# A change to a kernel

A Trainium2 kernel in Tile. Each change is traced through the code before it is run; then its result is given, and at the end why.

## The inputs

From the reference program:

~~~python
kernel_name = 'mk_prb_d1_jaxref_r4_01d94d'
~~~

The reference program's inputs, by name, type and shape:

~~~text
L0_attn_x: float32 [2, 2048, 256]
L0_attn_Wq: float32 [256, 256]
L0_attn_bq: float32 [256]
L0_attn_Wk: float32 [256, 256]
L0_attn_bk: float32 [256]
L0_attn_Wv: float32 [256, 256]
L0_attn_bv: float32 [256]
L0_attn_Wu: float32 [256, 256]
L0_attn_bu: float32 [256]
L0_attn_Wo: float32 [256, 256]
L0_attn_bo: float32 [256]
L0_attn_scale: float32 [256]
L0_ffn_Wg: float32 [8, 256]
L0_ffn_ln_scale: float32 [8, 256]
L0_ffn_ln_bias: float32 [8, 256]
L0_ffn_W1: float32 [8, 256, 64]
L0_ffn_b1: float32 [8, 64]
L0_ffn_W2: float32 [8, 64, 256]
L0_ffn_b2: float32 [8, 256]
~~~

## The kernel

This version passes the check below. Lines that stand in the diff are not repeated here, as marked.

~~~python
from contextlib import ExitStack
import concourse.bass as bass
import concourse.tile as tile
from concourse import mybir
from concourse.bass import ts
from concourse.masks import make_identity
from concourse._compat import with_exitstack
F32 = mybir.dt.float32
F32R = mybir.dt.float32r
BF16 = mybir.dt.bfloat16
I32 = mybir.dt.int32
AF = mybir.ActivationFunctionType
ALU = mybir.AluOpType
AX = mybir.AxisListType
PSUM = bass.MemoryType.PSUM
DRAM = bass.MemoryType.DRAM
P = 128
E = 256
HD = 32
NX = 8
HX = 64
NB, S = 2, 2048
N = NB * S
CG = 4
G = CG * P
NG = N // G
# ... lines 27 to 32 stand in the diff
def tile_linear_attention_and_experts(
    ctx: ExitStack,
    tc: tile.TileContext,
    x: bass.AP,
    wqku: bass.AP,
    wvg: bass.AP,
    wo: bass.AP,
    w1: bass.AP,
    w2: bass.AP,
    cols: bass.AP,
    bvg: bass.AP,
    b2: bass.AP,
    bo: bass.AP,
    out: bass.AP,
):
    nc = tc.nc
# ... lines 49 to 54 stand in the diff
    wqku_l = const.tile([P, 2, 3 * E], F32R, tag="wqku_l", name="wqku_l")
    wvg_h = const.tile([P, 2, E + NX], F32R, tag="wvg_h", name="wvg_h")
    wvg_l = const.tile([P, 2, E + NX], F32R, tag="wvg_l", name="wvg_l")
    wo_h = const.tile([P, 2, E], F32R, tag="wo_h", name="wo_h")
    wo_l = const.tile([P, 2, E], F32R, tag="wo_l", name="wo_l")
    cols_s = const.tile([P, 8], F32, tag="cols", name="cols_s")
    bvg_s = const.tile([P, E + NX], F32, tag="bvg", name="bvg_s")
    p1 = ctx.enter_context(tc.tile_pool(name="p1", bufs=1))
    pb = ctx.enter_context(tc.tile_pool(name="pb", bufs=21))
    p2 = ctx.enter_context(tc.tile_pool(name="p2", bufs=2))
    ps_sc = ctx.enter_context(tc.tile_pool(name="ps_sc", bufs=4, space=PSUM))
    ps_mm = ctx.enter_context(tc.tile_pool(name="ps_mm", bufs=4, space=PSUM))
    def mm(name):
        return ps_mm.tile([P, 512], F32, tag="mm", name=name)
    def big(shape, name):
        return pb.tile(shape, F32, tag="big", name=name)
    def load_x(g):
        t = p2.tile([P, CG, E], F32, tag="xs", name=f"xs{g}", bufs=2)
        nc.sync.dma_start(t, xv[g])
        return t
    first_x = load_x(0)
    ident = const.tile([P, P], F32, tag="ident", name="ident")
    make_identity(nc, ident)
    neg_half = const.tile([P, CG], F32, tag="neg_half", name="neg_half")
    nc.gpsimd.memset(neg_half, -0.5)
    half = const.tile([P, CG], F32, tag="half", name="half")
    nc.gpsimd.memset(half, 0.5)
    nc.scalar.dma_start(cols_s, cols)
    with ExitStack() as st:
        stage = st.enter_context(tc.tile_pool(name="stage", bufs=1))
        for w, h, l, n, name in (
            (wqku, wqku_h, wqku_l, 3 * E, "wqku"),
            (wvg, wvg_h, wvg_l, E + NX, "wvg"),
            (wo, wo_h, wo_l, E, "wo"),
        ):
            t = stage.tile([P, 2, n], F32, tag=name, name=f"{name}_s")
            wv = w.rearrange("(k p) m -> p k m", p=P)
            for m in (1, 0, 2) if n == 3 * E else (0,):
                r = slice(m * E, (m + 1) * E) if n == 3 * E else slice(0, n)
                nc.scalar.dma_start(t[:, :, r], wv[:, :, r])
                nc.scalar.copy(h[:, :, r], t[:, :, r])
                nc.vector.tensor_tensor(
                    l[:, :, r], t[:, :, r], h[:, :, r].bitcast(F32), ALU.subtract
                )
# ... lines 99 to 120 stand in the diff
        allow_small_or_imprecise_dtypes=True,
    )
    scale4 = const.tile([P, 2], F32, tag="scale4", name="scale4")
    nc.vector.tensor_scalar(scale4, cols_s[:, 6:8], 0.25, None, ALU.mult)
    oh = const.tile([P, NC, NX], BF16, tag="oh", name="oh")
    def split(src, h, l, copy=None):
        nc.scalar.copy(h, src)
        nc.vector.tensor_tensor(l, src, h.bitcast(F32), ALU.subtract)
    def project(xh, xl, w, f, name):
        pp = mm(f"pp_{name}")
        c = slice(w * E + f * P, w * E + (f + 1) * P)
        for k in range(2):
            nc.tensor.matmul(pp, wqku_h[:, k, c], xh[:, k, :], start=(k == 0), stop=False)
            nc.tensor.matmul(pp, wqku_h[:, k, c], xl[:, k, :], start=False, stop=False)
            nc.tensor.matmul(pp, wqku_l[:, k, c], xh[:, k, :], start=False, stop=(k == 1))
        xb = p2.tile([P, G], F32, tag="xb", name=f"xb_{name}")
        b = cols_s[:, 2 * w + f : 2 * w + f + 1]
        nc.scalar.activation(xb, pp, AF.Identity, bias=b, scale=1.0)
# ... lines 139 to 150 stand in the diff
            nc.vector.bn_aggr(mv[:, c, :], stats[:, c, :])
        nc.vector.tensor_scalar(ve, mv[:, :, 1], LN_EPS, None, ALU.add)
        nc.gpsimd.tensor_tensor(rstd, ve, neg_half, ALU.pow)
        for c in range(CG):
            nc.vector.tensor_scalar(
# ... lines 156 to 168 stand in the diff
            for f in range(2):
                name = f"{g}_{w}{f}"
                xb, th = project(xh, xl, w, f, name)
                ex = p2.tile([P, G], F32, tag="ex", name=f"ex_{name}")
# ... lines 173 to 178 stand in the diff
        for c in range(CG):
            pv = mm(f"pv{g}_{c}")
            o = pv[:, : E + NX]
            for k in range(2):
                h, l = xh[:, k, ts(c, P)], xl[:, k, ts(c, P)]
                nc.tensor.matmul(o, h, wvg_h[:, k, :], start=(k == 0), stop=False)
# ... lines 185 to 190 stand in the diff
        lg = vb[:, :, E:]
# ... lines 192 to 197 stand in the diff
        )
# ... lines 199 to 251 stand in the diff
            ]
            for c in range(CG):
                for h in range(4):
                    r = slice(h * HD, (h + 1) * HD)
                    nc.tensor.matmul(
                        psc[h][:, c, :], kT[r, f, ts(c, P)], qT[r, f, ts(c, P)],
                        start=True, stop=True,
                    )
# ... lines 260 to 267 stand in the diff
                if before[c] is not None:
                    nc.tensor.matmul(
                        po[:, ts(c, P)], before[c][:, f, :], qT[:, f, ts(c, P)],
                        start=first, stop=False, skip_group_check=True,
                    )
                    first = False
            for h in range(4):
                for c in range(CG):
                    nc.tensor.matmul(
                        po[h * HD : (h + 1) * HD, ts(c, P)],
                        v2[:, c, f * P + h * HD : f * P + (h + 1) * HD],
                        sT[h][:, c, :],
# ... lines 280 to 290 stand in the diff
            nc.tensor.matmul(
                pss[:, c : c + 1], sq[:, 0, ts(c, P)], ones, start=True, stop=True
            )
        ms = p2.tile([P, CG], F32, tag="ms", name=f"ms{g}")
        rms = p2.tile([P, CG], F32, tag="rms", name=f"rms{g}")
        rinv = p2.tile([P, CG], F32, tag="rinv", name=f"rinv{g}")
        nc.vector.tensor_scalar(ms, pss[:, :CG], 0.25 / E, None, ALU.mult)
# ... lines 298 to 305 stand in the diff
                o = py[:, ts(c, E)]
                for f in range(2):
                    r = ts(2 * h + c, P)
                    nc.tensor.matmul(o, gh[:, f, r], wo_h[:, f, :], start=(f == 0), stop=False)
                    nc.tensor.matmul(o, gh[:, f, r], wo_l[:, f, :], start=False, stop=False)
                    nc.tensor.matmul(o, gl[:, f, r], wo_h[:, f, :], start=False, stop=(f == 1))
# ... lines 312 to 326 stand in the diff
        for j in range(3):
            nc.sync.dma_start(full[ts(j, NX), :], b2)
        nc.sync.dma_start(bo_b, bo.to_broadcast([3 * NX, E]))
        nc.vector.tensor_tensor(full, full, bo_b, ALU.add)
        part = [pe.tile([3 * NX, E], BF16, tag=f"bp_{j}", name=f"bp_{j}", bufs=1) for j in range(3)]
        own = pe.tile([3 * NX, 3], F32, tag="bp_own", name="bp_own", bufs=1)
        nc.gpsimd.memset(own, 1.0)
        nc.gpsimd.affine_select(
            out=own, in_=own, compare_op=ALU.is_ge, fill=0.0,
            base=0, pattern=[[-NX, 3]], channel_multiplier=1,
        )
        nc.gpsimd.affine_select(
            out=own, in_=own, compare_op=ALU.is_ge, fill=0.0,
            base=NX - 1, pattern=[[NX, 3]], channel_multiplier=-1,
        )
        for j in range(3):
            nc.vector.tensor_copy(part[j], full)
            if j < 2:
                nc.vector.tensor_tensor(full, full, part[j], ALU.subtract)
        nc.vector.tensor_scalar(b2_p, part[0], own[:, 0:1], None, ALU.mult)
        for j in (1, 2):
            nc.vector.scalar_tensor_tensor(
                b2_p, part[j], own[:, j : j + 1], b2_p, ALU.mult, ALU.add
            )
# ... lines 351 to 381 stand in the diff
        c1, c2 = f32([P, NX], "c1"), f32([P, NX], "c2")
        nc.vector.tensor_copy(c1, nb)
        s = 1
        while s < NX:
            nc.vector.tensor_tensor(c2[:, s:], c1[:, s:], c1[:, :-s], ALU.add)
            nc.vector.tensor_copy(c2[:, :s], c1[:, :s])
            c1, c2 = c2, c1
            s *= 2
# ... lines 390 to 415 stand in the diff
        )
        row = f32([P, 1], "row")
        nc.gpsimd.iota(
            row, pattern=[[0, 1]], base=0, channel_multiplier=1,
            allow_small_or_imprecise_dtypes=True,
# ... lines 421 to 440 stand in the diff
        nc.vector.tensor_copy(rows, pid[:, BLK : 2 * BLK])
        nc.vector.scalar_tensor_tensor(
            ids_i, pid[:, :BLK], float(P), rows, ALU.mult, ALU.add
        )
        past = f32([3 * NX, BLK, NX], "past")
        nc.vector.tensor_tensor(
            past, iop[: 3 * NX, :BLK].unsqueeze(2).to_broadcast([3 * NX, BLK, NX]),
            c1[: 3 * NX, :].unsqueeze(1).to_broadcast([3 * NX, BLK, NX]), ALU.is_ge,
        )
        eb = f32([3 * NX, BLK], "eb")
        nc.vector.tensor_reduce(eb, past, AX.X, ALU.add)
        nc.vector.tensor_scalar(eb, eb, float(NX - 1), None, ALU.min)
        nc.vector.tensor_copy(eb_i, eb[0:1, :])
        own_i = pe.tile([3 * NX, 1], I32, tag="r_own", name="r_own", bufs=1)
        nc.gpsimd.iota(own_i, pattern=[[0, 1]], base=0, channel_multiplier=1)
        nc.vector.tensor_scalar(own_i, own_i, NX - 1, None, ALU.bitwise_and)
# ... lines 457 to 532 stand in the diff
            nc.gpsimd.indirect_dma_start(
                ey[:, c, :], None, eo,
                bass.IndirectOffsetOnAxis(ap=slot_i[:, n : n + 1], axis=0),
# ... lines 536 to 568 stand in the diff
    L0_ffn_ln_scale, L0_ffn_ln_bias, L0_ffn_W1, L0_ffn_b1, L0_ffn_W2, L0_ffn_b2,
):
    import numpy as np
    import concourse.bacc as bacc
    from concourse.bass_utils import run_bass_kernel_spmd
    def a(v):
        return np.asarray(v)
    def columns(v):
        return a(v).reshape(-1, P).T
    def halves(v):
        return v.reshape(NX, 2, P, -1).transpose(0, 2, 1, 3).reshape(NX, P, -1)
    bv = a(L0_attn_bv)
    ins = {
        "x": a(L0_attn_x).reshape(N, E),
        "wqku": np.concatenate([a(L0_attn_Wq).T, a(L0_attn_Wk).T, a(L0_attn_Wu).T], 1),
# ... lines 584 to 592 stand in the diff
        "bvg": np.concatenate([bv, np.zeros(NX, bv.dtype)])[None, :],
        "b2": a(L0_ffn_b2),
        "bo": a(L0_attn_bo)[None, :],
    }
    nc = bacc.Bacc("TRN2", target_bir_lowering=False, num_devices=1)
    arrays, args = {}, []
    for name, v in ins.items():
        v = np.ascontiguousarray(v)
        arrays[f"in_{name}"] = v
        args.append(
            nc.dram_tensor(f"in_{name}", v.shape, mybir.dt.from_np(v.dtype), kind="ExternalInput").ap()
        )
    args.append(nc.dram_tensor("out", (N, E), F32, kind="ExternalOutput").ap())
    with tile.TileContext(nc) as tc:
        tile_linear_attention_and_experts(tc, *args)
    r = run_bass_kernel_spmd(nc, [arrays], core_ids=[0])
    return r.results[0]["out"].reshape(NB, S, E)
~~~

## The check

Each version is built for the chip and then run in the instruction-level simulator with its race detector on. The run must end, and the outputs must be finite and agree with the reference within bounds. A version can fail by a data race, a semaphore race, a deadlock, NaN or inf, wrong values, a read of memory that it has not written, or a refusal by the build. The simulator fills memory that was never written with NaN and refuses most reads of bytes that still belong to an earlier tile. Tile gives a tile its slot at its first write; tiles of one tag take their slots in the order in which the code first writes them, while other ready work may be reordered; a deadlock over slots is found when the kernel is built. The race detector takes semaphore waits and drains, with what follows from them, as order. Queue order serves between TensorE's matmuls and transposes, except in the row-tile case below; on another engine it does not order a compute instruction's write after an earlier compute instruction's read, whatever the distance. It also counts as data races, when nothing orders them, two engines on one PSUM bank and 32-partition quadrant, reads included; two matmuls from different row tiles of one tiling mode into one bank and quadrant; and two Pool instructions in which different Q7 cores both read or both write the same 16 partitions, the cores being counted from each operand's start partition. A wait on an engine's compute instruction covers its earlier compute instructions. Most reads of SBUF or PSUM bytes last written under another tensor's name are refused, padding included.

## Change 1, to the kernel above

~~~diff
--- before.py
+++ after.py
@@ -27,6 +27,10 @@
 NC = N // P
 GB = S // G
 BLK = (N + NX * (P - 1)) // P
+XB = 1
+WB = 4
+GBF = 6
+PRE = 4
 LN_EPS = 1e-5
 RMS_EPS = 1e-8
 @with_exitstack
@@ -49,6 +53,8 @@
     const = ctx.enter_context(tc.tile_pool(name="const", bufs=1))
     dram = ctx.enter_context(tc.tile_pool(name="dram", bufs=1, space=DRAM))
     eo = dram.tile([BLK * P, E], F32, tag="eo", name="eo")
+    xn = dram.tile([N, E], F32, tag="xn", name="xn")
+    w2_p = dram.tile([NX, P, E], F32R, tag="w2_p", name="w2_p")
     xv = x.rearrange("(g c p) e -> g p c e", c=CG, p=P)
     ov = out.rearrange("(g c p) e -> g p c e", c=CG, p=P)
     wqku_h = const.tile([P, 2, 3 * E], F32R, tag="wqku_h", name="wqku_h")
@@ -99,22 +105,35 @@
         nc.scalar.dma_start(bvg_s, bvg.to_broadcast([P, E + NX]))
     ones = const.tile([P, 1], F32, tag="ones", name="ones")
     nc.gpsimd.memset(ones, 1.0)
-    causal = const.tile([P, CG, P], F32, tag="causal", name="causal")
+    causal = const.tile([P, P], F32, tag="causal", name="causal")
     nc.gpsimd.memset(causal, 1.0)
     nc.gpsimd.affine_select(
         out=causal, in_=causal, compare_op=ALU.is_ge, fill=0.0,
-        base=0, pattern=[[0, CG], [1, P]], channel_multiplier=-1,
+        base=0, pattern=[[1, P]], channel_multiplier=-1,
     )
-    bmask = const.tile([P, 4, 4, HD], F32, tag="bmask", name="bmask")
-    nc.gpsimd.memset(bmask, 1.0)
+    states = [const.tile([P, 2, P], F32, tag=f"state{i}", name=f"state{i}") for i in range(8)]
+    for t in states:
+        nc.gpsimd.memset(t, 0.0)
+    up = const.tile([P, P], BF16, tag="up", name="up")
+    nc.gpsimd.memset(up, 1.0)
     nc.gpsimd.affine_select(
-        out=bmask, in_=bmask, compare_op=ALU.is_ge, fill=0.0,
-        base=0, pattern=[[0, 4], [-HD, 4], [0, HD]], channel_multiplier=1,
+        out=up, in_=up, compare_op=ALU.is_gt, fill=0.0,
+        base=0, pattern=[[1, P]], channel_multiplier=-1,
     )
-    nc.gpsimd.affine_select(
-        out=bmask, in_=bmask, compare_op=ALU.is_ge, fill=0.0,
-        base=HD - 1, pattern=[[0, 4], [HD, 4], [0, HD]], channel_multiplier=-1,
+    oneb = const.tile([P, P], BF16, tag="oneb", name="oneb")
+    nc.gpsimd.memset(oneb, 1.0)
+    iop = const.tile([P, P], F32, tag="iop", name="iop")
+    nc.gpsimd.iota(
+        iop, pattern=[[1, P]], base=0, channel_multiplier=0,
+        allow_small_or_imprecise_dtypes=True,
     )
+    chosen = const.tile([P, NX], F32, tag="chosen", name="chosen")
+    nc.gpsimd.memset(chosen, 0.0)
+    chosen_b = const.tile([P, NX], BF16, tag="chosen_b", name="chosen_b")
+    nc.gpsimd.memset(chosen_b, 0.0)
+    place = const.tile([P, NC], F32, tag="place", name="place")
+    place0 = const.tile([P, NC], F32, tag="place0", name="place0")
+    isp = const.tile([P, NC, P], BF16, tag="isp", name="isp")
     rank8 = const.tile([P, CG, NX], F32, tag="rank8", name="rank8")
     nc.gpsimd.iota(
         rank8, pattern=[[0, CG], [-1, NX]], base=NX, channel_multiplier=0,
@@ -139,12 +158,15 @@
         th = p2.tile([P, G], F32, tag="th", name=f"th_{name}")
         nc.scalar.activation(th, xb, AF.Tanh, scale=0.5)
         return xb, th
-    def tokens(g):
+    ln = {}
+    def norm(g):
         xs = first_x if g == 0 else load_x(g)
         stats = p2.tile([P, CG, 6], F32, tag="stats", name=f"stats{g}")
         mv = p2.tile([P, CG, 2], F32, tag="mv", name=f"mv{g}")
         ve = p2.tile([P, CG], F32, tag="ve", name=f"ve{g}")
+        ve2 = p2.tile([P, CG], F32, tag="ve2", name=f"ve2_{g}")
         rstd = p2.tile([P, CG], F32, tag="rstd", name=f"rstd{g}")
+        r2 = p2.tile([P, CG], F32, tag="r2", name=f"r2_{g}")
         for c in range(CG):
             nc.vector.bn_stats(stats[:, c, :], xs[:, c, :])
         for c in range(CG):
@@ -156,13 +178,27 @@
                 xs[:, c, :], xs[:, c, :], mv[:, c, 0:1], rstd[:, c : c + 1],
                 ALU.subtract, ALU.mult,
             )
-        xh = p1.tile([P, 2, G], F32R, tag="xh", name=f"xh{g}")
-        xl = p1.tile([P, 2, G], F32R, tag="xl", name=f"xl{g}")
+        nc.vector.tensor_tensor(ve2, mv[:, :, 1], rstd, ALU.mult)
+        nc.vector.tensor_tensor(ve2, ve2, rstd, ALU.mult)
+        nc.vector.tensor_scalar(ve2, ve2, LN_EPS, None, ALU.add)
+        nc.gpsimd.tensor_tensor(r2, ve2, neg_half, ALU.pow)
+        x2 = p2.tile([P, CG, E], F32, tag="x2", name=f"x2_{g}", bufs=1)
+        for c in range(CG):
+            nc.scalar.activation(x2[:, c, :], xs[:, c, :], AF.Copy, scale=r2[:, c : c + 1])
+        nc.sync.dma_start(xn.rearrange("(g c p) e -> g p c e", c=CG, p=P)[g], x2)
+        ln[g] = xs
+    def tokens(g):
+        xs = ln.pop(g)
+        xh = p2.tile([P, 2, G], F32R, tag="xh", name=f"xh{g}", bufs=XB)
+        xl = p2.tile([P, 2, G], F32R, tag="xl", name=f"xl{g}", bufs=XB)
         for k in range(2):
             pt = mm(f"pt{g}_{k}")
             for c in range(CG):
                 nc.tensor.transpose(pt[:, ts(c, P)], xs[:, c, ts(k, P)], ident)
             split(pt, xh[:, k, :], xl[:, k, :])
+        yield 0.9
+        if g + 1 < NG:
+            norm(g + 1)
         qkT = []
         for w in (1, 0):
             t = big([P, 2, G], f"qk{w}_{g}")
@@ -173,6 +209,7 @@
                 nc.scalar.activation(ex, xb, AF.Exp)
                 nc.vector.scalar_tensor_tensor(ex, ex, 1.0, th, ALU.add, ALU.mult)
                 nc.vector.scalar_tensor_tensor(t[:, f, :], ex, 0.0, xb, ALU.min, ALU.max)
+                yield 1.3
             qkT.append(t)
         kT, qT = qkT
         vb = p1.tile([P, CG, E + NX], F32, tag="vb", name=f"vb{g}")
@@ -185,6 +222,8 @@
                 nc.tensor.matmul(o, h, wvg_l[:, k, :], start=False, stop=False)
                 nc.tensor.matmul(o, l, wvg_h[:, k, :], start=False, stop=(k == 1))
             nc.vector.tensor_tensor(vb[:, c, :], o, bvg_s, ALU.add)
+            if c % 2:
+                yield 1.3
         v2 = big([P, CG, E], f"v2_{g}")
         nc.scalar.activation(v2, vb[:, :, :E], AF.Tanh, scale=0.5)
         nc.vector.scalar_tensor_tensor(v2, v2, 1.0, vb[:, :, :E], ALU.add, ALU.mult)
@@ -192,6 +231,7 @@
         m1 = p2.tile([P, CG], F32, tag="m1", name=f"m1_{g}")
         eq = p2.tile([P, CG, NX], F32, tag="eq", name=f"eq{g}")
         m2 = p2.tile([P, CG], F32, tag="m2", name=f"m2_{g}")
+        og = oh[:, ts(g, CG), :]
         nc.vector.tensor_reduce(m1, lg, AX.X, ALU.max)
         nc.vector.tensor_tensor(
             eq, lg, m1.unsqueeze(2).to_broadcast([P, CG, NX]), ALU.is_equal
@@ -199,53 +239,57 @@
         nc.vector.tensor_tensor(eq, eq, rank8, ALU.mult)
         nc.vector.tensor_reduce(m2, eq, AX.X, ALU.max)
         nc.vector.tensor_tensor(
-            oh[:, ts(g, CG), :], eq, m2.unsqueeze(2).to_broadcast([P, CG, NX]), ALU.is_equal
-        )
+            og, eq, m2.unsqueeze(2).to_broadcast([P, CG, NX]), ALU.is_equal
+        )
+        pr = mm(f"pr{g}")
+        o = pr[:, : CG * NX]
+        o3 = o.rearrange("p (c e) -> p c e", e=NX)
+        nc.tensor.matmul(o, up, og.rearrange("p c e -> p (c e)"), start=True, stop=False)
+        for c in range(CG - 1):
+            nc.tensor.matmul(
+                o3[:, c + 1 :, :], oneb,
+                og[:, c : c + 1, :].to_broadcast([P, CG - 1 - c, NX]),
+                start=False, stop=False,
+            )
+        nc.tensor.matmul(
+            o3, oneb, chosen_b.unsqueeze(1).to_broadcast([P, CG, NX]), start=False, stop=True
+        )
+        nc.vector.tensor_tensor(eq, o3, og, ALU.mult)
+        r = slice(g * CG, (g + 1) * CG)
+        nc.vector.tensor_reduce(place[:, r], eq, AX.X, ALU.add)
+        nc.vector.tensor_reduce(m1s := p2.tile([P, NX], F32, tag="m1s", name=f"m1s{g}"),
+                                og.rearrange("p c e -> p e c"), AX.X, ALU.add)
+        nc.vector.tensor_tensor(chosen, chosen, m1s, ALU.add)
+        nc.vector.tensor_copy(chosen_b, chosen)
+        pi = p2.tile([P, CG], I32, tag="pi", name=f"pi{g}")
+        lo = p2.tile([P, CG], F32, tag="lo", name=f"lo{g}")
+        nc.vector.tensor_copy(pi, place[:, r])
+        nc.vector.tensor_scalar(pi, pi, P - 1, None, ALU.bitwise_and)
+        nc.vector.tensor_copy(lo, pi)
+        nc.vector.tensor_tensor(place0[:, r], place[:, r], lo, ALU.subtract)
+        for c in range(CG):
+            nc.vector.tensor_scalar(
+                isp[:, g * CG + c, :], iop, lo[:, c : c + 1], None, ALU.is_equal
+            )
         u2 = big([P, 2, G], f"u2_{g}")
         for f in range(2):
             xb, th = project(xh, xl, 2, f, f"{g}_u{f}")
             nc.vector.scalar_tensor_tensor(u2[:, f, :], th, 1.0, xb, ALU.add, ALU.mult)
-        return kT, qT, u2, v2
+            yield 1.3
+        ready[g] = kT, qT, u2, v2
     state = None
-    def attention(g, kT, qT, u2, v2):
-        nonlocal state
+    nstate = 0
+    def attention(g):
+        nonlocal state, nstate
+        kT, qT, u2, v2 = ready.pop(g)
         kt = p1.tile([P, 2, CG, P], F32, tag="kt", name=f"kt{g}")
         for f in range(2):
             pk = mm(f"pk{g}_{f}")
             for c in range(CG):
                 nc.tensor.transpose(pk[:, ts(c, P)], kT[:, f, ts(c, P)], ident)
             nc.scalar.copy(kt[:, f].rearrange("p c d -> p (c d)"), pk)
-        kv = p1.tile([P, CG, 2, P], F32, tag="kv", name=f"kv{g}")
-        for h in range(2):
-            pkv = mm(f"pkv{g}_{h}")
-            for c in range(2):
-                for f in range(2):
-                    nc.tensor.matmul(
-                        pkv[:, ts(2 * c + f, P)], kt[:, f, 2 * h + c, :],
-                        v2[:, 2 * h + c, ts(f, P)], start=True, stop=True,
-                    )
-            nc.vector.tensor_tensor(
-                kv[:, 2 * h : 2 * h + 2].rearrange("p c f d -> p (c f d)"), pkv,
-                bmask.rearrange("p a h d -> p (a h d)"), ALU.mult,
-            )
-        before = []
-        if g % GB == 0:
-            state = None
-        for c in range(CG):
-            before.append(state)
-            n = g * CG + c + 1
-            if n % (S // P) == 0:
-                continue
-            new = p2.tile([P, 2, P], F32, tag="state", name=f"state{n}", bufs=6)
-            if state is None:
-                nc.gpsimd.tensor_copy(new, kv[:, c])
-            else:
-                nc.gpsimd.tensor_tensor(new, state, kv[:, c], ALU.add)
-            state = new
-        sq = p1.tile([P, 2, G], F32, tag="sq", name=f"sq{g}")
-        gh = p1.tile([P, 2, G], F32R, tag="gh", name=f"gh{g}")
-        gl = p1.tile([P, 2, G], F32R, tag="gl", name=f"gl{g}")
-        for f in range(2):
+        yield 0.9
+        def scores(f):
             psc = [
                 ps_sc.tile([P, CG, P], F32, tag="sc", name=f"psc{g}_{f}{h}")
                 for h in range(4)
@@ -260,8 +304,15 @@
             sT = []
             for h in range(4):
                 s = p2.tile([P, CG, P], F32, tag="sT", name=f"sT{g}_{f}{h}", bufs=4)
-                nc.vector.tensor_tensor(s, psc[h], causal, ALU.mult)
+                nc.vector.tensor_tensor(
+                    s, psc[h], causal.unsqueeze(1).to_broadcast([P, CG, P]), ALU.mult
+                )
                 sT.append(s)
+            return sT
+        sq = p1.tile([P, 2, G], F32, tag="sq", name=f"sq{g}")
+        gh = p1.tile([P, 2, G], F32R, tag="gh", name=f"gh{g}")
+        gl = p1.tile([P, 2, G], F32R, tag="gl", name=f"gl{g}")
+        def outputs(f, sT):
             po = mm(f"po{g}_{f}")
             first = True
             for c in range(CG):
@@ -280,11 +331,46 @@
                         start=False, stop=(c == CG - 1), skip_group_check=True,
                     )
             nc.scalar.activation(sq[:, f, :], po, AF.Square)
-            gT = p2.tile([P, G], F32, tag="gT", name=f"gT{g}_{f}")
+            gT = p2.tile([P, G], F32, tag="gT", name=f"gT{g}_{f}", bufs=1)
             nc.vector.scalar_tensor_tensor(
                 gT, po, scale4[:, f : f + 1], u2[:, f, :], ALU.mult, ALU.mult
             )
             split(gT, gh[:, f, :], gl[:, f, :])
+        sT = scores(0)
+        yield 3.5
+        before = []
+        if g % GB == 0:
+            state = None
+        for h in range(2):
+            pkv = mm(f"pkv{g}_{h}")
+            for c in range(2):
+                for f in range(2):
+                    nc.tensor.matmul(
+                        pkv[:, ts(2 * c + f, P)], kt[:, f, 2 * h + c, :],
+                        v2[:, 2 * h + c, ts(f, P)], start=True, stop=True,
+                    )
+            for c in range(2):
+                before.append(state)
+                if (g * CG + 2 * h + c + 1) % (S // P) == 0:
+                    continue
+                new = states[nstate % 8]
+                nstate += 1
+                for i in range(4):
+                    r = slice(i * HD, (i + 1) * HD)
+                    o = pkv[r, ts(c, E)].rearrange("p (f d) -> p f d", f=2)[:, :, r]
+                    if state is None:
+                        nc.vector.tensor_copy(new[r, :, r], o)
+                    else:
+                        nc.vector.tensor_tensor(new[r, :, r], state[r, :, r], o, ALU.add)
+                state = new
+        yield 1.7
+        outputs(0, sT)
+        yield 2.0
+        sT = scores(1)
+        yield 3.5
+        yield 0.01
+        outputs(1, sT)
+        yield 2.0
         pss = mm(f"pss{g}")
         nc.gpsimd.tensor_tensor(sq[:, 0, :], sq[:, 0, :], sq[:, 1, :], ALU.add)
         for c in range(CG):
@@ -298,8 +384,8 @@
         nc.gpsimd.tensor_tensor(rms, ms, half, ALU.pow)
         nc.vector.tensor_scalar(rms, rms, RMS_EPS, None, ALU.add)
         nc.vector.reciprocal(rinv, rms)
-        res = big([P, CG, E], f"res{g}")
-        nc.sync.dma_start(res, xv[g])
+        rt = big([P, CG, E], f"res{g}")
+        nc.sync.dma_start(rt, xv[g])
         for h in range(2):
             py = mm(f"py{g}_{h}")
             for c in range(2):
@@ -312,15 +398,31 @@
             for c in range(2):
                 n = 2 * h + c
                 nc.vector.scalar_tensor_tensor(
-                    res[:, n, :], py[:, ts(c, E)], rinv[:, n : n + 1],
-                    res[:, n, :], ALU.mult, ALU.add,
+                    rt[:, n, :], py[:, ts(c, E)], rinv[:, n : n + 1],
+                    rt[:, n, :], ALU.mult, ALU.add,
                 )
-        return res
+            yield 1.3
+        res[g] = rt
     slot_i = const.tile([P, NC], I32, tag="slot_i", name="slot_i")
     ids_i = const.tile([P, BLK], I32, tag="ids_i", name="ids_i")
     eb_i = const.tile([1, BLK], I32, tag="eb_i", name="eb_i")
     eb_oh = const.tile([3 * NX, BLK], BF16, tag="eb_oh", name="eb_oh")
     b2_p = const.tile([3 * NX, E], BF16, tag="b2_p", name="b2_p")
+    def w2_parts(pe):
+        w2v = w2.rearrange("(m o) k n -> o k m n", o=2)
+        pv = w2_p.rearrange("(m o) k n -> o k m n", o=2)
+        M = NX // 2
+        t = pe.tile([P, M, E], F32, tag="w2_s", name="w2_s", bufs=1)
+        h = pe.tile([P, M, E], F32R, tag="w2_h", name="w2_h", bufs=1)
+        l = pe.tile([P, M, E], F32R, tag="w2_l", name="w2_l", bufs=1)
+        for o in range(2):
+            nc.sync.dma_start(t[ts(o, HX)], w2v[o])
+        for m in range(2):
+            r = slice(2 * m, 2 * m + 2)
+            split(t[:, r, :], h[:, r, :], l[:, r, :])
+        for o in range(2):
+            nc.sync.dma_start(pv[o, :HX], h[ts(o, HX)])
+            nc.sync.dma_start(pv[o, HX:], l[ts(o, HX)])
     def bias_parts(pe):
         full = pe.tile([3 * NX, E], F32, tag="bp_full", name="bp_full", bufs=1)
         bo_b = pe.tile([3 * NX, E], F32, tag="bp_bo", name="bp_bo", bufs=1)
@@ -351,31 +453,10 @@
     def route(pe):
         def f32(shape, tag):
             return pe.tile(shape, F32, tag=f"r_{tag}", name=f"r_{tag}", bufs=1)
-        up = f32([P, P], "up")
-        nc.gpsimd.memset(up, 1.0)
-        nc.gpsimd.affine_select(
-            out=up, in_=up, compare_op=ALU.is_gt, fill=0.0,
-            base=0, pattern=[[1, P]], channel_multiplier=-1,
-        )
-        upb = pe.tile([P, P], BF16, tag="r_upb", name="r_upb", bufs=1)
-        nc.gpsimd.tensor_copy(upb, up)
-        oneb = pe.tile([P, P], BF16, tag="r_oneb", name="r_oneb", bufs=1)
-        nc.gpsimd.memset(oneb, 1.0)
-        ohf = oh.rearrange("p c e -> p (c e)")
-        pr = mm("pr")
-        nc.tensor.matmul(pr[:, : NC * NX], upb, ohf, start=True, stop=True)
         pc = mm("pc")
-        nc.tensor.matmul(pc[:, : NC * NX], oneb, ohf, start=True, stop=True)
-        a, b = f32([P, NC, NX], "a"), f32([P, NC, NX], "b")
-        nc.vector.tensor_copy(a.rearrange("p c e -> p (c e)"), pc[:, : NC * NX])
-        s = 1
-        while s < NC:
-            nc.vector.tensor_tensor(b[:, s:, :], a[:, s:, :], a[:, :-s, :], ALU.add)
-            nc.vector.tensor_copy(b[:, :s, :], a[:, :s, :])
-            a, b = b, a
-            s *= 2
+        nc.tensor.matmul(pc[:, :NX], oneb, chosen_b, start=True, stop=True)
         n_i = pe.tile([P, NX], I32, tag="r_ni", name="r_ni", bufs=1)
-        nc.vector.tensor_scalar(n_i, a[:, NC - 1, :], float(P - 1), None, ALU.add)
+        nc.vector.tensor_scalar(n_i, pc[:, :NX], float(P - 1), None, ALU.add)
         nc.vector.tensor_scalar(n_i, n_i, 7, None, ALU.arith_shift_right)
         nb = f32([P, NX], "nb")
         nc.vector.tensor_copy(nb, n_i)
@@ -390,26 +471,18 @@
         off = f32([P, NX], "off")
         nc.vector.tensor_tensor(off, c1, nb, ALU.subtract)
         nc.vector.tensor_scalar(off, off, float(P), None, ALU.mult)
-        nc.vector.tensor_tensor(b[:, 1:, :], a[:, :-1, :], pr[:, NX : NC * NX].rearrange("p (c e) -> p c e", e=NX), ALU.add)
-        nc.vector.tensor_copy(b[:, 0, :], pr[:, :NX])
-        nc.vector.tensor_tensor(b, b, off.unsqueeze(1).to_broadcast([P, NC, NX]), ALU.add)
-        nc.vector.tensor_tensor(b, b, oh, ALU.mult)
-        slot = f32([P, NC], "slot")
-        nc.vector.tensor_reduce(slot, b, AX.X, ALU.add)
-        nc.vector.tensor_copy(slot_i, slot)
-        hi_i = pe.tile([P, NC], I32, tag="r_hi", name="r_hi", bufs=1)
-        lo_i = pe.tile([P, NC], I32, tag="r_lo", name="r_lo", bufs=1)
-        nc.vector.tensor_scalar(hi_i, slot_i, 7, None, ALU.arith_shift_right)
-        nc.vector.tensor_scalar(lo_i, slot_i, P - 1, None, ALU.bitwise_and)
-        hi, lo = f32([P, NC], "hif"), f32([P, NC], "lof")
-        nc.vector.tensor_copy(hi, hi_i)
-        nc.vector.tensor_copy(lo, lo_i)
-        iop = pe.tile([P, P], F32, tag="r_iop", name="r_iop", bufs=1)
+        b = f32([P, NC, NX], "b")
+        nc.vector.tensor_tensor(b, oh, off.unsqueeze(1).to_broadcast([P, NC, NX]), ALU.mult)
+        start = f32([P, NC], "start")
+        nc.vector.tensor_reduce(start, b, AX.X, ALU.add)
+        block = f32([P, NC], "block")
+        nc.vector.tensor_tensor(block, start, place0, ALU.add)
+        iob = f32([P, BLK], "iob")
         nc.gpsimd.iota(
-            iop, pattern=[[1, P]], base=0, channel_multiplier=0,
+            iob, pattern=[[P, BLK]], base=0, channel_multiplier=0,
             allow_small_or_imprecise_dtypes=True,
         )
-        chunk = f32([P, NC], "chunk")
+        chunk = pe.tile([P, NC], BF16, tag="r_chunk", name="r_chunk", bufs=1)
         nc.gpsimd.iota(
             chunk, pattern=[[1, NC]], base=0, channel_multiplier=0,
             allow_small_or_imprecise_dtypes=True,
@@ -421,20 +494,21 @@
         )
         isb = pe.tile([P, NC, BLK], BF16, tag="r_isb", name="r_isb", bufs=1)
         nc.vector.tensor_tensor(
-            isb, hi.unsqueeze(2).to_broadcast([P, NC, BLK]),
-            iop[:, :BLK].unsqueeze(1).to_broadcast([P, NC, BLK]), ALU.is_equal,
+            isb, block.unsqueeze(2).to_broadcast([P, NC, BLK]),
+            iob.unsqueeze(1).to_broadcast([P, NC, BLK]), ALU.is_equal,
         )
         cr = pe.tile([P, NC, 2, BLK], BF16, tag="r_cr", name="r_cr", bufs=1)
         nc.vector.tensor_tensor(
             cr[:, :, 0, :], isb, chunk.unsqueeze(2).to_broadcast([P, NC, BLK]), ALU.mult
         )
-        nc.vector.tensor_scalar(cr[:, :, 1, :], isb, row, None, ALU.mult)
+        nc.scalar.activation(cr[:, :, 1, :], isb, AF.Copy, scale=row)
+        slot = f32([P, NC], "slot")
+        nc.vector.tensor_tensor(slot, start, place, ALU.add)
+        nc.vector.tensor_copy(slot_i, slot)
         pid = mm("pid")
         for c in range(NC):
-            isp = pe.tile([P, P], BF16, tag="r_isp", name=f"r_isp{c}", bufs=3)
-            nc.vector.tensor_scalar(isp, iop, lo[:, c : c + 1], None, ALU.is_equal)
             nc.tensor.matmul(
-                pid[:, : 2 * BLK], isp, cr[:, c].rearrange("p a b -> p (a b)"),
+                pid[:, : 2 * BLK], isp[:, c, :], cr[:, c].rearrange("p a b -> p (a b)"),
                 start=(c == 0), stop=(c == NC - 1),
             )
         rows = f32([P, BLK], "rows")
@@ -457,76 +531,74 @@
         own = f32([3 * NX, 1], "ownf")
         nc.vector.tensor_copy(own, own_i)
         nc.vector.tensor_scalar(eb_oh, eb, own, None, ALU.is_equal)
-    QB = 4
-    def normed(b0):
-        n = min(QB, BLK - b0)
-        xg = big([P, QB, E], f"xg{b0}")
-        stats = pe.tile([P, QB, 6], F32, tag="e_st", name=f"e_st{b0}")
-        mv = pe.tile([P, QB, 2], F32, tag="e_mv", name=f"e_mv{b0}")
-        r = pe.tile([P, QB], F32, tag="e_r", name=f"e_r{b0}")
-        for i in range(n):
+    def experts():
+        xg, xTs, hs, ws = {}, {}, {}, {}
+        def fetch(b):
+            e = nc.sync.value_load(eb_i[0:1, b : b + 1], min_val=0, max_val=NX - 1)
+            w1_s = pe.tile([P, 2 * HX + 5], F32, tag="w1", name=f"w1_{b}", bufs=WB)
+            nc.sync.dma_start(w1_s, w1[bass.ds(e, 1)].rearrange("o p c -> p (o c)"))
+            w2_s = pe.tile([P, E], F32R, tag="w2", name=f"w2_{b}", bufs=WB)
+            nc.sync.dma_start(w2_s, w2_p[bass.ds(e, 1)].rearrange("o p c -> p (o c)"))
+            ws[b] = w1_s, w2_s
+            t = pe.tile([P, E], F32, tag="xg", name=f"xg{b}", bufs=GBF)
             nc.gpsimd.indirect_dma_start(
-                xg[:, i, :], None, x,
-                bass.IndirectOffsetOnAxis(ap=ids_i[:, b0 + i : b0 + i + 1], axis=0),
-            )
-        for i in range(n):
-            nc.vector.bn_stats(stats[:, i, :], xg[:, i, :])
-            nc.vector.bn_aggr(mv[:, i, :], stats[:, i, :])
-        nc.vector.tensor_scalar(
-            r[:, :n], mv[:, :n, 1], 1.0 + LN_EPS, LN_EPS * LN_EPS, ALU.mult, ALU.add
-        )
-        nc.gpsimd.tensor_tensor(r[:, :n], r[:, :n], neg_half[:, :n], ALU.pow)
-        for i in range(n):
-            nc.vector.tensor_scalar(
-                xg[:, i, :], xg[:, i, :], mv[:, i, 0:1], r[:, i : i + 1],
-                ALU.subtract, ALU.mult,
-            )
-        return xg
-    def experts(b0, xg, i0):
-        two = [b for b in (b0, b0 + 1) if b < BLK]
-        w2_s = pe.tile([P, E + 1], F32, tag="w2", name=f"w2_{b0}", bufs=3)
-        ph = mm(f"ph{b0}")
-        for j, b in enumerate(two):
-            e = nc.sync.value_load(eb_i[0:1, b : b + 1], min_val=0, max_val=NX - 1)
-            w1_s = pe.tile([P, 2 * HX + 4], F32, tag="w1", name=f"w1_{b}", bufs=4)
-            nc.sync.dma_start(w1_s, w1[bass.ds(e, 1)].rearrange("o p c -> p (o c)"))
-            nc.sync.dma_start(
-                w2_s[ts(j, HX), :], w2[bass.ds(e, 1)].rearrange("o p c -> p (o c)")
-            )
+                t, None, xn, bass.IndirectOffsetOnAxis(ap=ids_i[:, b : b + 1], axis=0)
+            )
+            xg[b] = t
+        def turn(b):
+            t, (w1_s, _) = xg.pop(b), ws[b]
             pt = mm(f"pxt{b}")
-            xT = pe.tile([P, 2, P], F32, tag="xT", name=f"xT{b}", bufs=3)
+            xT = pe.tile([P, 2, P], F32, tag="xT", name=f"xT{b}", bufs=2)
             for k in range(2):
-                nc.tensor.transpose(pt[:, ts(k, P)], xg[:, i0 + j, ts(k, P)], ident)
+                nc.tensor.transpose(pt[:, ts(k, P)], t[:, ts(k, P)], ident)
             for k in range(2):
                 sc, bi = w1_s[:, 2 * HX + k : 2 * HX + k + 1], w1_s[:, 2 * HX + 2 + k : 2 * HX + 3 + k]
                 if k:
                     nc.scalar.activation(xT[:, k, :], pt[:, ts(k, P)], AF.Identity, bias=bi, scale=sc)
                 else:
                     nc.vector.tensor_scalar(xT[:, k, :], pt[:, ts(k, P)], sc, bi, ALU.mult, ALU.add)
+            xTs[b] = xT
+        def hidden(b):
+            xT, (w1_s, _) = xTs.pop(b), ws[b]
+            ph = mm(f"ph{b}")
             for k in range(2):
                 nc.tensor.matmul(
-                    ph[ts(j, HX), :P], w1_s[:, ts(k, HX)], xT[:, k, :],
-                    start=(k == 0), stop=(k == 1),
+                    ph[:, :P], w1_s[:, ts(k, HX)].unsqueeze(1).to_broadcast([P, 2, HX]),
+                    xT[:, k, :], start=(k == 0), stop=(k == 1),
                 )
-        hT = pe.tile([P, P], F32, tag="hT", name=f"hT{b0}")
-        m = HX * len(two)
-        nc.scalar.activation(hT[:m, :], ph[:m, :P], AF.Gelu, bias=w2_s[:m, E : E + 1], scale=1.0)
-        for j, b in enumerate(two):
-            po = mm(f"peo{b}")
+            hT = pe.tile([P, P], F32, tag="hT", name=f"hT{b}")
+            hh = pe.tile([P, P], F32R, tag="hh", name=f"hh{b}")
+            hl = pe.tile([HX, P], F32R, tag="hl", name=f"hl{b}")
+            nc.scalar.activation(hT, ph[:, :P], AF.Gelu, bias=w1_s[:, 2 * HX + 4 : 2 * HX + 5], scale=1.0)
+            nc.scalar.copy(hh, hT)
+            nc.vector.tensor_tensor(hl, hT[:HX, :], hh[:HX, :].bitcast(F32), ALU.subtract)
+            hs[b] = hh, hl
+        def output(b):
+            (hh, hl), (_, w2_s) = hs.pop(b), ws.pop(b)
+            po = mm(f"peo{b}")[:, :E]
             nc.tensor.matmul(
-                po[:, :E], eb_oh[:, b : b + 1].to_broadcast([3 * NX, P]), b2_p,
+                po, eb_oh[:, b : b + 1].to_broadcast([3 * NX, P]), b2_p,
                 start=True, stop=False,
             )
-            nc.tensor.matmul(
-                po[:, :E], hT[ts(j, HX), :], w2_s[ts(j, HX), :E], start=False, stop=True
-            )
+            nc.tensor.matmul(po, hh, w2_s, start=False, stop=False)
+            nc.tensor.matmul(po, hl, w2_s[:HX, :], start=False, stop=True)
             o = pe.tile([P, E], F32, tag="eo", name=f"eo{b}", bufs=3)
-            if j:
-                nc.scalar.copy(o, po[:, :E])
-            else:
-                nc.vector.tensor_copy(o, po[:, :E])
+            nc.scalar.copy(o, po)
             nc.sync.dma_start(eo[ts(b, P), :], o)
-    def finish(g, res):
+        for b in range(min(PRE, BLK)):
+            fetch(b)
+        for b in range(BLK + 2):
+            if b < BLK:
+                turn(b)
+                if b + PRE < BLK:
+                    fetch(b + PRE)
+            if 0 <= b - 1 < BLK:
+                hidden(b - 1)
+            if 0 <= b - 2 < BLK:
+                output(b - 2)
+            yield 1.0
+    def finish(g):
+        rt = res.pop(g)
         ey = big([P, CG, E], f"ey{g}")
         for c in range(CG):
             n = g * CG + c
@@ -536,33 +608,43 @@
             )
         for h in range(2):
             r = slice(2 * h, 2 * h + 2)
-            nc.vector.tensor_tensor(res[:, r, :], res[:, r, :], ey[:, r, :], ALU.add)
-            nc.sync.dma_start(ov[g][:, r, :], res[:, r, :])
+            nc.vector.tensor_tensor(rt[:, r, :], rt[:, r, :], ey[:, r, :], ALU.add)
+            nc.sync.dma_start(ov[g][:, r, :], rt[:, r, :])
     ready, res = {}, {}
-    def T(g):
-        ready[g] = tokens(g)
-    def A(g):
-        res[g] = attention(g, *ready.pop(g))
-    def F(g):
-        finish(g, res.pop(g))
+    def chain(*gens):
+        for g in gens:
+            yield from g
+    def act(f, *a):
+        f(*a)
+        yield 0.0
+    def weave(*parts):
+        parts = [[g, w, 0.0] for g, w in parts]
+        while parts:
+            p = min(parts, key=lambda p: p[2] / p[1])
+            try:
+                p[2] += next(p[0])
+            except StopIteration:
+                parts.remove(p)
+    TW, AW, EW = 11.3, 16.2, 41.0
     with ExitStack() as st:
-        bias_parts(st.enter_context(tc.tile_pool(name="pbias", bufs=1)))
-    T(0); T(1); A(0); T(2); A(1); T(3); T(4); A(2); T(5); T(6); A(3); T(7)
+        pool = st.enter_context(tc.tile_pool(name="pbias", bufs=1))
+        norm(0)
+        weave((tokens(0), TW))
+        bias_parts(pool)
+        w2_parts(pool)
+        weave((tokens(1), TW))
+    weave((attention(0), AW), (tokens(2), TW))
+    weave((attention(1), AW), (tokens(3), TW))
+    weave((attention(2), AW), (tokens(4), TW))
+    weave((attention(3), AW), (tokens(5), TW))
+    weave((attention(4), AW), (chain(tokens(6), tokens(7)), 2 * TW))
     with ExitStack() as st:
         route(st.enter_context(tc.tile_pool(name="proute", bufs=1)))
     pe = ctx.enter_context(tc.tile_pool(name="pe", bufs=2))
-    A(4)
-    xg = {0: normed(0)}
-    for b in range(0, BLK, 2):
-        if b % QB == 0 and b + QB < BLK:
-            xg[b + QB] = normed(b + QB)
-        experts(b, xg[b - b % QB], b % QB)
-        if b == 12:
-            A(5)
-    A(6)
-    for g in range(5): F(g)
-    A(7)
-    for g in range(5, 8): F(g)
+    weave((attention(5), AW), (experts(), EW))
+    weave((chain(attention(6), attention(7)), 2 * AW), (chain(*[act(finish, g) for g in range(6)]), 0.1))
+    finish(6)
+    finish(7)
 def kernel(
     L0_attn_x, L0_attn_Wq, L0_attn_bq, L0_attn_Wk, L0_attn_bk, L0_attn_Wv, L0_attn_bv,
     L0_attn_Wu, L0_attn_bu, L0_attn_Wo, L0_attn_bo, L0_attn_scale, L0_ffn_Wg,
@@ -584,9 +666,10 @@
         "wvg": np.concatenate([a(L0_attn_Wv).T, a(L0_ffn_Wg).T], 1),
         "wo": a(L0_attn_Wo).T,
         "w1": np.concatenate(
-            [halves(a(v)) for v in (L0_ffn_W1, L0_ffn_ln_scale, L0_ffn_ln_bias)], 2
+            [halves(a(v)) for v in (L0_ffn_W1, L0_ffn_ln_scale, L0_ffn_ln_bias)]
+            + [np.tile(a(L0_ffn_b1), 2)[:, :, None]], 2
         ),
-        "w2": np.concatenate([a(L0_ffn_W2), a(L0_ffn_b1)[:, :, None]], 2),
+        "w2": a(L0_ffn_W2),
         "cols": np.concatenate(
             [columns(v) for v in (L0_attn_bq, L0_attn_bk, L0_attn_bu, L0_attn_scale)], 1
         ),
~~~

### Trace

1. Hunks in order.
- Constants XB=1, WB=4, GBF=6, PRE=4; DRAM tiles `xn`, `w2_p` (F32R).
- `causal` shrinks to [P,P]; `bmask` goes; eight const `states`, `up`, `oneb`, `iop`, `chosen`, `chosen_b`, `place`, `place0`, `isp` [P,32,128] bf16 are added.
- `norm(g)` splits off and writes `x2` (bufs=1) to `xn`; `tokens` becomes a generator.
- Per-group routing matmuls into `pr` (tag mm).
- `attention`: `kv` goes; state is built from `pkv` diagonal blocks on VectorE.
- `w2_parts`, a shorter `route`, a pipelined `experts`, a woven schedule, host `w1` with 133 columns.

2. Tag "big", 21 slots: can an allocation wait on a release that depends on it? `tokens` takes 4 (kT, qT, v2, u2); `attention` takes `rt`, held until `finish`, and frees 4. After T0, T1: 8. A0‖T2 peaks at 13 and ends at 9. A1‖T3: 14, then 10. A2‖T4: 15, then 11. A3‖T5: 16, then 12. A4‖T6,T7: 12+8+1 = 21 at worst, ending at 17. A5 peaks at 18 and ends at 14 (res0..5, T6, T7). Last weave: A6 runs to its first yield, then the finish chain, whose yields are 0.0, runs all six. Each `ey` plus `res` frees without needing a later allocation. The count never passes 21.

3. Tag "mm", 4 banks: is a tile held across a yield? `pt`, `pp`, `pv`, `pr`, `pk`, `pkv`, `po`, `py`, `pxt`, `ph`, `peo` each have their readers written before the next yield. `pss` is read by `ms` before the `py` loop. Every release depends only on earlier code, so no cycle forms. `sT` (bufs=4) is read by `outputs(0)` before `scores(1)` is written.

4. Tags "xs" (2) and "xh"/"xl" (1). xs0 comes from `first_x`; `norm(1)` is called after the transposes of T0; xs2 is loaded after the transposes of T1, with xs0 long released. No two `tokens` generators interleave: T6 and T7 are chained. xh(g+1) waits on T(g)'s `project` matmuls, which come earlier.

5. Expert pipeline, BLK = (4096+1016)//128 = 39. fetch 0..3 fill the four w1 and w2 slots. At b=0: turn(0), then fetch(4). w1_4 needs w1_0's slot, freed by hidden(0) at b=1; w2_4 needs w2_0's, freed by output(0) at b=2. Both releases come later in code than fetch(4). Is that a cycle? hidden(0) needs xT0, w1_0, an mm tile and hT, none depending on fetch(4). output(0) needs hh0, w2_0, `eo0`. Its store `nc.sync.dma_start(eo[ts(b, P), :], o)` shares the sync queue with the fetches, but w2_0's release depends on the matmuls, not on that store. The "eo" tag has 3 slots, and other ready work may be reordered ahead of a slot-waiting DMA.

6. Same question through the ordered tag "mm". Order: pxt0, [A5 tiles], pxt1, ph0, pxt2, ph1, peo0, pxt3, ph2, peo1, pxt4, ph3, peo2. pxt4 (b=4) is read with w1_4, which needs hidden(0), placed earlier. peo4 (b=6) needs w2_4, freed by peo0. In general pxt(b) needs ph(b−4) done and peo(b) needs peo(b−4) done, both earlier in the tag order. At b=38 the last turn needs ph34; b=40 issues output(38). "xg": fetch(b+4) follows turn(b), five live of six. No cycle results; the fetches merely stall.

7. `pr` accumulation. First matmul `start=True` writes all 32 columns on 128 partitions with `up` (1 where column > partition: earlier tokens). c=0 adds chunk 0 totals to chunks 1..3, c=2 to chunk 3. The last adds `chosen_b`, read before its update for this group. The Trainium skill's page "PSUM — Partial Sum Buffer" says later matmuls accumulate where the bit is set; all 32 are set. `chosen` is at most 32 per entry, exact in bf16. `place` is the rank within the expert; `lo = place & 127`; `place0` is the rest. Since `off` is a multiple of 128, `block = start + place0` matches `iob` = 128·j. `chunk` in bf16 holds 0..31 exactly. The `pid` product still gives chunk and row.

8. State ring. For each i, `new[r, :, r]` reads `pkv` partitions r, columns r of each f; `pkv[:, ts(2c+f, P)]` lies inside `ts(c, E)` at f·128, so the index is right. Off-diagonal blocks keep the `memset(t, 0.0)`. One group holds at most five states of eight; `before` tiles are read by `outputs(1)` before the next attention overwrites them, and attentions never interleave. g=3, chunk 16 skips; g=4 resets `state`. One input is in SBUF and one in PSUM, all starting at the same partition. `before` is assigned before `outputs(0)` runs.

9. `xn` values. `xs` has variance var·rstd²; `ve2` computes this plus eps, and `x2 = xs·r2` is the second norm. The old form gave 1/sqrt(var(1+eps)+eps²), algebraically equal. All eight norms are written before `experts`. Empty slots give id 0, a valid row. `xs` is only read afterwards.

10. `w2_parts`. Host `w2` is [8,64,256]. `w2v[o]` is [64,4,256] into partitions 64o..; expert 2m+o lands at `pv[o]`, rows 0..63 high, 64..127 low. All of `w2_p` is written. Source and destination are both F32R on sync. The Trainium skill's page "DMA: Bandwidth & Descriptors" warns that a float32r source is read as float32, so a float32r destination always casts, and that casting is for GpSimd's SWDGE only. `nc.sync.dma_start(pv[o, :HX], h[ts(o, HX)])` has the F32R destination `w2_p`, and `nc.sync.dma_start(w2_s, w2_p[...])` has the F32R tile `w2_s`. Both are issued from SP. The passing code fills its F32R tiles by `nc.scalar.copy` and `tensor_tensor` from an F32 stage, never by DMA. By that page these DMAs are refused at build.

11. Remaining places. `hidden`: the stationary `w1_s[...].to_broadcast([P, 2, HX])` duplicates 64 columns, so `ph` holds the hidden twice, with b1 tiled twice in column 132. `hh·w2_s` gives hh·high + hh·low, and `hl·w2_s[:HX]` adds the rest: values are right. The `peo` group mixes K=24, 128 and 64, all starting at partition 0, so the same row start. In `turn`, both engines read `pt` as before and Tile serializes them. `route` writes I32 `n_i` from PSUM `pc` on VectorE, which is legal.

12. Space. Const grows by 8 KiB (`states`) + 8 KiB (`isp`) + about 1.5 KiB, less 3.5 KiB. `kv` (4 KiB) and `state` (6 KiB) go, `x2` adds 4 KiB, `gT` drops 2 KiB. `pbias` gains 12 KiB and `pe` about 6 KiB of `xg`. The total is left open.

13. Weighing. Slots, routing indices, the state ring and expert arithmetic all close on quoted lines. One fault remains, independent of schedule: sync-queue DMAs into float32r destinations, first met when `w2_parts` is traced, before any simulation. Space overflow is a second, unproven route to the same outcome. The forecast is a refusal by the build.

Verdict before the run: the build refuses it (chance of passing: 22 in 100).

### Result

The version was refused by the build.

~~~text
ValueError: only gpsimd can initiate dmas that cast (dtypes that differ, or float32r to float32r), but attempted to cast in_=AP(tensor=Tile(name='w2_h_423', shape=VecI64([128, 4, 256]), dtype=dt.float32r, base_partition=0, manual_sbuf_range=None, manual_base_name=None, donated_from=None), offset=0, ap=[[1024, 64], [256, 4], [1, 256]], const_val=None, runtime_checks=(), dep_tracking_offset=None) to out=AP(tensor=Tile(name='w2_p_62', shape=VecI64([8, 128, 256]), dtype=dt.float32r, base_partition=0, manual_sbuf_range=None, manual_base_name=None, donated_from=None), offset=0, ap=[[256, 64], [65536, 4], [1, 256]], const_val=None, runtime_checks=(), dep_tracking_offset=None)
  line 690, in kernel: tile_linear_attention_and_experts(tc, *args)
  line 634, in tile_linear_attention_and_experts: w2_parts(pool)
  line 424, in w2_parts: nc.sync.dma_start(pv[o, :HX], h[ts(o, HX)])
~~~

## Trying a fix

Step 10 of the trace found this fault. The message names its first DMA: `w2_h_423` [128, 4, 256] into `w2_p_62` [8, 128, 256], float32r to float32r, issued at line 424 from SP. The `l` store and the `w2_s` load repeat the slip.

~~~diff
--- before.py
+++ after.py
@@ -30,5 +30,5 @@
 XB = 1
 WB = 4
-GBF = 6
+GBF = 4
 PRE = 4
 LN_EPS = 1e-5
@@ -55,5 +55,5 @@
     eo = dram.tile([BLK * P, E], F32, tag="eo", name="eo")
     xn = dram.tile([N, E], F32, tag="xn", name="xn")
-    w2_p = dram.tile([NX, P, E], F32R, tag="w2_p", name="w2_p")
+    w2_p = dram.tile([NX, P, E], F32, tag="w2_p", name="w2_p")
     xv = x.rearrange("(g c p) e -> g p c e", c=CG, p=P)
     ov = out.rearrange("(g c p) e -> g p c e", c=CG, p=P)
@@ -422,6 +422,6 @@
             split(t[:, r, :], h[:, r, :], l[:, r, :])
         for o in range(2):
-            nc.sync.dma_start(pv[o, :HX], h[ts(o, HX)])
-            nc.sync.dma_start(pv[o, HX:], l[ts(o, HX)])
+            nc.sync.dma_start(pv[o, :HX], h[ts(o, HX)].bitcast(F32))
+            nc.sync.dma_start(pv[o, HX:], l[ts(o, HX)].bitcast(F32))
     def bias_parts(pe):
         full = pe.tile([3 * NX, E], F32, tag="bp_full", name="bp_full", bufs=1)
@@ -538,5 +538,5 @@
             w1_s = pe.tile([P, 2 * HX + 5], F32, tag="w1", name=f"w1_{b}", bufs=WB)
             nc.sync.dma_start(w1_s, w1[bass.ds(e, 1)].rearrange("o p c -> p (o c)"))
-            w2_s = pe.tile([P, E], F32R, tag="w2", name=f"w2_{b}", bufs=WB)
+            w2_s = pe.tile([P, E], F32, tag="w2", name=f"w2_{b}", bufs=WB)
             nc.sync.dma_start(w2_s, w2_p[bass.ds(e, 1)].rearrange("o p c -> p (o c)"))
             ws[b] = w1_s, w2_s
@@ -576,4 +576,6 @@
         def output(b):
             (hh, hl), (_, w2_s) = hs.pop(b), ws.pop(b)
+            w2_r = pe.tile([P, E], F32R, tag="w2_r", name=f"w2_r{b}", bufs=1)
+            nc.scalar.copy(w2_r, w2_s)
             po = mm(f"peo{b}")[:, :E]
             nc.tensor.matmul(
@@ -581,7 +583,7 @@
                 start=True, stop=False,
             )
-            nc.tensor.matmul(po, hh, w2_s, start=False, stop=False)
-            nc.tensor.matmul(po, hl, w2_s[:HX, :], start=False, stop=True)
-            o = pe.tile([P, E], F32, tag="eo", name=f"eo{b}", bufs=3)
+            nc.tensor.matmul(po, hh, w2_r, start=False, stop=False)
+            nc.tensor.matmul(po, hl, w2_r[:HX, :], start=False, stop=True)
+            o = pe.tile([P, E], F32, tag="eo", name=f"eo{b}", bufs=2)
             nc.scalar.copy(o, po)
             nc.sync.dma_start(eo[ts(b, P), :], o)
~~~

All three DMAs now see F32 on both sides, and `nc.scalar.copy` makes the float32r operand from values already rounded. `w2_r` costs 1 KiB per partition. The printed tiles come close to the space limit, so `GBF = 4` and two `eo` slots give back 3 KiB; their slots free on earlier code. A space overflow or a slot deadlock hidden by the first fault remains the main risk, and passing is somewhat likelier than not. Chance of passing: 58 in 100.

The patched version was refused by the build.

~~~text
AssertionError: matmul: the stationary operand (lhsT) lowers to [[133, 128], [0, 2], [1, 64]], which must be a [K, M] pattern with exactly one free dimension (got 3 dims including the partition dim); slice or rearrange lhsT so its free dims merge (the compiler back end: "RHS AP can only have one free dimension")
  line 646, in tile_linear_attention_and_experts: weave((attention(5), AW), (experts(), EW))
  line 627, in weave: p[2] += next(p[0])
  line 598, in experts: hidden(b - 1)
  line 565, in hidden: nc.tensor.matmul(
~~~

### A second try, on top of the first

The first cause held: the trace passes `w2_parts`, where the casting DMA was refused, and reaches `hidden`. A fault that it hid now shows. The stationary operand lowers to [[133, 128], [0, 2], [1, 64]]: 128 partitions at the row step 133, which is 2 * 64 + 5 columns of `w1_s`, then a repeat of step 0 and count 2, then 64 unit steps. The two free dims do not merge, and only one is allowed. The change set it off with `w1_s[:, ts(k, HX)].unsqueeze(1).to_broadcast([P, 2, HX])`. A repair has to supply the same hidden rows on both partition halves, since `hh` meets high and low rows of `w2_r`. Two matmuls into `ph[ts(j, HX), :P]`, the form of the passing kernel, need no wider `w1`. The broadcasts of `oneb`'s partners are moving operands; that of `eb_oh` has one free dim.

~~~diff
--- before.py
+++ after.py
@@ -562,9 +562,10 @@
             xT, (w1_s, _) = xTs.pop(b), ws[b]
             ph = mm(f"ph{b}")
-            for k in range(2):
-                nc.tensor.matmul(
-                    ph[:, :P], w1_s[:, ts(k, HX)].unsqueeze(1).to_broadcast([P, 2, HX]),
-                    xT[:, k, :], start=(k == 0), stop=(k == 1),
-                )
+            for j in range(2):
+                for k in range(2):
+                    nc.tensor.matmul(
+                        ph[ts(j, HX), :P], w1_s[:, ts(k, HX)], xT[:, k, :],
+                        start=(k == 0), stop=(k == 1),
+                    )
             hT = pe.tile([P, P], F32, tag="hT", name=f"hT{b}")
             hh = pe.tile([P, P], F32R, tag="hh", name=f"hh{b}")
~~~

Each stationary operand now has 64 columns in one free dim, and the halves of `ph` lie in different quadrants, so neither `start` clears the other's bits. Both use all 128 rows, hence one row tile. No tile is added. What remains is the untested tail: the space total, the slots of "big" at 21, and the simulated values and races. The arithmetic closes on the printed lines, so passing is likelier than not. Chance of passing: 67 in 100.

The patched version passed the check.

The pass confirms that both refusals are gone; the patched version was not run on a chip. The patch cures both faults. It gives up two "xg" slots and one "eo" slot, and adds a copy per block into the single `w2_r`; no run showed that the slot cuts were needed. The first try's "The printed tiles come close to the space limit" was not checked by a sum here. The loops over `j` and `k` issue four matmuls per block, two per half. Doubling the columns in the host's `w1` would be another place to mend; it was not run.

## Why change 1 failed

The first refusal rests on the rule of step 10: float32r to float32r counts as a cast, and only gpsimd may start such a DMA. The message and the Trainium skill's page "DMA: Bandwidth & Descriptors" agree. Before the change no printed DMA touched a float32r tile: `nc.scalar.copy` and `tensor_tensor` filled them on chip.

The second refusal rests on another rule: a matmul's stationary operand must be a [K, M] pattern with exactly one free dimension. A repeat of a 64-column slice needs a step of 0 and then a step of 1, which no single dimension can carry. Repeating one column is different: `eb_oh[:, b : b + 1].to_broadcast([3 * NX, P])` is a single dimension of step 0, and the build accepts it. Before the change `hidden`'s work was done by matmuls with the plain slice `w1_s[:, ts(k, HX)]`, one output half per block. The first refusal hid this one, because `w2_parts` is traced before `experts`.

On a chip. The build refuses this version, so no program exists and nothing reaches a chip.

The trace in hindsight. The forecast of a refusal was right, and step 10 decided it: it quoted the line that the first message names, and also named the load in `fetch`.

Step 11 accepted the second fault. It judged the values of `w1_s[...].to_broadcast([P, 2, HX])` and not the shape of the stationary operand, so step 13's "One fault remains" is false.

Step 2's count holds: A5 ends at 17+1−4 = 14. Step 5's slot waits on w1 and w2 close in the patched version, which keeps four slots for each and builds. Step 6 misplaces A5's tiles in the "mm" order: `weave` runs `attention(5)` first, so its two `pk` tiles come before pxt0, and no A5 tile lies between pxt0 and pxt1; this has no bearing on either refusal.

Step 12 left the space total open. The patched version fits, but it takes 3 KiB from "xg" and "eo" and adds 1 KiB for `w2_r`, so whether the change fits with its own slot counts was not run.

To carry over. When a change adds a DMA that touches a float32r tile or DRAM tensor, check the destination dtype and the issuing engine: a float32r destination counts as a cast even from a float32r source, and only GpSimd may issue it. When it broadcasts, slices or rearranges a matmul's stationary operand, check that the free dimensions of the pattern merge into exactly one. A first refusal at build says nothing about the lines traced after it.
